# A change to a kernel

A Trainium2 kernel in raw Bass. Each change is traced through the code before it is run; then its result is given, and at the end why.

## The reference

~~~python
import numpy as np
import jax
import jax.numpy as jnp
def _softmax(x, axis=-1):
    return jax.nn.softmax(x, axis=axis)
def _gelu(x):
    return jax.nn.gelu(x, approximate=True)
def _silu(x):
    return jax.nn.silu(x)
def _sigmoid(x):
    return jax.nn.sigmoid(x)
def _layernorm(x, axis=-1, eps=1e-5):
    m = jnp.mean(x, axis=axis, keepdims=True)
    v = jnp.var(x, axis=axis, keepdims=True)
    return (x - m) / jnp.sqrt(v + eps)
def _scatter_add(tgt, idx, src, axis=0):
    return tgt.at[idx].add(src)
def _segment_sum(src, seg, n):
    return jax.ops.segment_sum(src, seg, n)
kernel_name = 'mk_adj_preln_d1_adj_512_4799a3'
def setup_inputs(seed: int = 0):
    np.random.seed(seed)
    _w = jnp.asarray
    def _rec_inputs():
        import jax
        import jax.numpy as jnp
        _gk = jax.random.key(seed)
        x = -0.0002928 + 1 * jax.random.normal(jax.random.fold_in(_gk, 1), (8192, 512), jnp.float32)
        _a = jax.random.bernoulli(jax.random.fold_in(_gk, 2), 0.000488281, (8192, 8192))
        _a = jnp.logical_or(_a, jnp.swapaxes(_a, -1, -2))
        _a = jnp.logical_or(_a, jnp.eye(8192, dtype=bool))
        _af = _a.astype(jnp.float32)
        _af = _af * jax.random.uniform(jax.random.fold_in(_gk, 3), (8192, 8192), jnp.float32, 0.05, 5.41998)
        adj = _af
        return x, adj
    x, adj = _rec_inputs()
    def _L0_gnn_setup():
        import jax, jax.numpy as jnp
        import numpy as np
        N = 8192
        D = 512
        EPS = 1e-12
        key = jax.random.key(seed)
        k1, k2 = jax.random.split(key)
        cur = jax.random.normal(k1, (N, D), dtype=jnp.float32)
        incidence_m = jax.random.normal(k2, (N, N), dtype=jnp.float32)
        return {'cur': cur, 'incidence_m': incidence_m}
    _L0_gnn_all = _L0_gnn_setup()
    _L0_gnn_in = {k: v for k, v in _L0_gnn_all.items() if k in ()}
    del _L0_gnn_all
    return {
        "x": x,
        "adj": adj,
    }
def reference(x, adj):
    import jax
    import jax.numpy as jnp
    def _L0_gnn_ref(cur, incidence_m):
        import jax, jax.numpy as jnp
        import numpy as np
        N = 8192
        D = 512
        EPS = 1e-12
        mask = incidence_m > 0
        head = jax.lax.stop_gradient(mask.astype(incidence_m.dtype))
        head = head / jnp.maximum(jnp.sqrt(jnp.sum(head * head, axis=-1, keepdims=True)), EPS)
        inc = incidence_m + head
        edge_fea = inc @ cur
        edge_degree = jnp.sum(inc, axis=-1, keepdims=True)
        return edge_fea / edge_degree
    h = jnp.maximum(_layernorm(x, axis=-1), 0.0)
    x = x + _L0_gnn_ref(h, adj)
    return x
_drawn_inputs = setup_inputs
def setup_inputs(seed=0):
    import zlib
    import numpy as np
    out = dict(_drawn_inputs(seed))
    spreads = {}
    factors = {}
    for name, (base, spread) in spreads.items():
        noise = np.random.default_rng([zlib.crc32(name.encode()), seed]).standard_normal(out[name].shape)
        drawn = base * np.exp(spread * noise) if base else spread * noise
        out[name] = jnp.asarray(drawn.astype(out[name].dtype))
    for name, factor in factors.items():
        out[name] = (out[name] * factor).astype(out[name].dtype)
    return out
~~~

## The kernel

This version passes the check below. Parts that the changes do not touch are left out, as marked.

~~~python
import concourse.bass as bass
from concourse import mybir
from contextlib import ExitStack
P = 128
def add_graph_layer(nc, x, adj, out):
# ... lines 6 to 11 stand in the diff
    N, D = x.shape
    TILES = N // P
    EPS_NORM = 1e-5
    EPS_HEAD = 1e-12
    SEGS = 8
    SEG = N // SEGS
    CAND = 8 * SEGS
    QUARTERS = 4
    QCOLS = N // QUARTERS
    SEGS_Q = SEGS // QUARTERS
    SLOTS = 24
    BIAS = 128
    TOP = BIAS + N - 1
    OWN = 11
# ... lines 26 to 28 left out
    ROWS = 4
    LN = N // (P * ROWS)
# ... lines 31 to 36 left out
    adj_t = adj.rearrange("(t p) n -> t p n", p=P)
    ctx = ExitStack()
    with ctx:
        def sb(name, shape, dt):
            return ctx.enter_context(nc.sbuf_tensor(name, shape, dt))
        def sem(name):
            return ctx.enter_context(nc.semaphore(name))
# ... lines 44 to 46 left out
        A = sb("adj_tile", [P, 2, N], fp32)
        G = sb("gathered", [P, 2, OWN + 1, D], fp32)
        diag = sb("diag", [P, 2, OWN, P], fp32)
        ident = sb("ident", [P, P], fp32)
        ones = sb("ones", [P, 1], fp32)
        junk = sb("junk", [P, 2, QCOLS], bf16)
        xres = sb("x_residual", [P, 2, D], fp32)
# ... lines 54 to 98 stand in the diff
        badl = sb("bad_list", [1, TILES], fp32)
        badu = sb("bad_list_int", [1, TILES], u32)
        badn = sb("bad_number", [1, 1], fp32)
        badnu = sb("bad_number_int", [1, 1], u32)
# ... lines 103 to 117 left out
        acc = [ctx.enter_context(nc.psum_tensor(f"acc{b}", [P, D], fp32)) for b in range(2)]
        poff = ctx.enter_context(nc.psum_tensor("poff", [P, 512], fp32))
        pspill = ctx.enter_context(nc.psum_tensor("pspill", [P, 512], fp32))
# ... lines 121 to 131 left out
        ln_done = sem("ln_done")
        h_stored = [sem(f"h_stored{b}") for b in range(4)]
        adj_loaded = [[sem(f"adj_loaded{b}{q}") for q in range(QUARTERS)] for b in range(2)]
        x_loaded = [sem(f"x_loaded{b}") for b in range(2)]
# ... lines 136 to 154 stand in the diff
        root_ready = sem("root_ready")
        weigh = sem("weigh")
        inc_ready = sem("inc_ready")
        diag_ready = sem("diag_ready")
        gathered = [[sem(f"gathered{b}{g}") for g in range(len(GROUPS) + 1)] for b in range(2)]
        acc_ready = sem("acc_ready")
        out_ready = sem("out_ready")
# ... lines 162 to 173 left out
        d_mm = sem("d_mm")
        d_out = sem("d_out")
        d_stored = sem("d_stored")
# ... lines 177 to 182 stand in the diff
        def _(sp):
            def ln_load(i, b):
                sp.dma_start(xin[:, b], x_ln[i * 4 + b]).then_inc(ln_loaded[b], 16)
# ... lines 186 to 196 stand in the diff
                sp.dma_start(xres[:, b], x_t[i * 2 + b]).then_inc(x_loaded[b], 16)
            def store_tile(i, b):
                hold(sp, out_ready, i * 2 + b + 1)
                sp.dma_start(out_t[i * 2 + b], osb[:, b]).then_inc(out_stored[b], 16)
            for b in range(4):
                ln_load(0, b)
            def ln_chunks(first, end):
                with sp.Fori(first, end) as i:
# ... lines 205 to 218 stand in the diff
                for b in range(2):
                    load_tile(i, b)
                    store_tile(i - 2, b)
                    hold(sp, out_stored[b], i * 16 - 16)
                    load_x(i - 1, b)
            for b in range(2):
                store_tile(LAST - 1, b)
                sp.wait_ge(out_stored[b], 16 * (TILES // 2 - 1))
# ... lines 227 to 229 left out
            for b in range(2):
                sp.wait_ge(out_stored[b], 16 * (TILES // 2))
            sp.wait_ge(list_ready, 1)
            n = sp.value_load(badnu[0:1, 0:1], min_val=0, max_val=TILES)
            with sp.If(n > 0):
                with sp.Fori(0, n) as j:
                    t = sp.value_load(badu[0:1, bass.ds(j, 1)], min_val=0, max_val=TILES - 1)
                    sp.dma_start(A[:, 0, :], adj_t[t]).then_inc(d_adj, 16)
                    sp.dma_start(xres[:, 0], x_t[t]).then_inc(d_x, 16)
                    for c in range(NCH):
                        if c >= 2:
                            sp.wait_ge(d_mm, j * KB + (c - 1) * HCH)
                        sp.dma_start(G[:, c % 2, 0:HCH, :], h_blk[c]).then_inc(d_h[c % 2], 16)
                    sp.wait_ge(d_out, j + 1)
                    sp.dma_start(out_t[t], osb[:, 0]).then_inc(d_stored, 16)
                    hold(sp, d_stored, j * 16 + 16)
        @block.gpsimd
        def _(pool):
            steps = [0]
            def step(ins):
                steps[0] += 1
                ins.then_inc(const_step, 1)
                pool.wait_ge(const_step, steps[0])
            step(nc.gpsimd.memset(ident[:], 0.0))
            step(nc.gpsimd.affine_select(out=ident[:], in_=ident[:], compare_op=ALU.not_equal, fill=1.0,
                                         base=0, pattern=[[-1, P]], channel_multiplier=1))
            step(nc.gpsimd.memset(ones[:], 1.0))
# ... lines 257 to 263 stand in the diff
                                allow_small_or_imprecise_dtypes=True))
            step(nc.gpsimd.iota(lane[:], pattern=[[1, P]], base=0, channel_multiplier=0,
                                allow_small_or_imprecise_dtypes=True))
            step(nc.gpsimd.iota(pay[:, :, 1], pattern=[[0, SPILL]], base=0, channel_multiplier=1,
                                allow_small_or_imprecise_dtypes=True))
            step(nc.gpsimd.memset(tri[:], 1.0))
            step(nc.gpsimd.affine_select(out=tri[:], in_=tri[:], compare_op=ALU.is_gt, fill=0.0,
                                         base=0, pattern=[[1, P]], channel_multiplier=-1))
            pool.sem_inc(consts_set, 1)
            nc.gpsimd.memset(G[:, 0], 0.0).then_inc(zeroed, 1)
            nc.gpsimd.memset(G[:, 1], 0.0).then_inc(zeroed, 1)
            pool.wait_ge(zeroed, 2)
            for b in range(4):
                pool.wait_ge(h_stored[b], 16 * (LN // 4))
            def gather(b, s, column, done):
                nc.gpsimd.indirect_dma_start(
                    out=G[:, b, s, :], out_offset=None, in_=h[:, :],
                    in_offset=bass.IndirectOffsetOnAxis(ap=column, axis=0),
                    bounds_check=N - 1, oob_is_err=False).then_inc(done, 16)
# ... lines 283 to 292 stand in the diff
                        last.then_inc(onehot_ready, 1)
                    gather(b, s, idx[:, b, s:s + 1], gathered[b][0 if s < GROUPS[0][1] else 1])
                hold(pool, spidx_ready, i * 2 + b + 1)
                gather(b, OWN, spidx[:, b:b + 1], gathered[b][2])
            for b in range(2):
                gather_tile(0, b, first=True)
# ... lines 299 to 302 left out
        def _(act):
            def ln_sqrt(i, b):
                act.wait_ge(ln_var, i * 4 + b + 1)
                nc.scalar.activation(sd[:, b % 2], ve[:, b % 2], ACT.Sqrt).then_inc(ln_root, 1)
            def ln_apply(i, b, first=False):
                act.wait_ge(ln_scaled, i * 4 + b + 1)
                if not first or b >= 2:
                    act.wait_ge(h_stored[(b + 2) % 4], i * 16 + 16 * (b >= 2))
                for j in range(ROWS):
                    last = nc.scalar.activation(hst[:, b % 2, j], xin[:, b, j], ACT.Relu,
                                                bias=nb[:, b % 2, j:j + 1], scale=rs[:, b % 2, j:j + 1])
                last.then_inc(ln_done, 1)
# ... lines 315 to 359 stand in the diff
                with act.Fori(0, n) as j:
                    act.wait_ge(d_count, j + 1)
                    nc.scalar.activation(drt[:], dcnt[:], ACT.Sqrt).then_inc(d_root, 1)
        @block.vector
        def _(dve):
            LNS = ROWS + ROWS + 1
            def ln_chunk(i, b):
                base = i * (4 * LNS) + b * LNS
                p = b % 2
                dve.wait_ge(ln_loaded[b], i * 16 + 16)
                for j in range(ROWS):
                    nc.vector.bn_stats(st[:, p, j], xin[:, b, j]).then_inc(ln_stat, 1)
                for j in range(ROWS):
                    hold(dve, ln_stat, base + j + 1)
                    nc.vector.bn_aggr(mv[:, p, j], st[:, p, j]).then_inc(ln_stat, 1)
                dve.wait_ge(ln_stat, base + 2 * ROWS)
                nc.vector.tensor_scalar(ve[:, p], mv[:, p, :, 1], EPS_NORM, None, ALU.add).then_inc(ln_var, 1)
                dve.wait_ge(ln_root, i * 4 + b + 1)
                nc.vector.reciprocal(rs[:, p], sd[:, p]).then_inc(ln_stat, 1)
                dve.wait_ge(ln_stat, base + LNS)
                nc.vector.scalar_tensor_tensor(out=nb[:, p], in0=mv[:, p, :, 0], scalar=-1.0, in1=rs[:, p],
                                               op0=ALU.mult, op1=ALU.mult).then_inc(ln_scaled, 1)
            for b in range(2):
                ln_chunk(0, b)
# ... lines 384 to 394 stand in the diff
                    hold(dve, adj_loaded[b][g // SEGS_Q], i * 16 + 16)
                nc.vector.max(out=cv[:, b, 8 * g:8 * g + 8],
                              in_=A[:, b, g * SEG:(g + 1) * SEG]).then_inc(vals_found, 1)
            def find_places(i, b, g):
# ... lines 399 to 538 stand in the diff
                    if t:
# ... lines 540 to 580 stand in the diff
            step(nc.vector.tensor_copy(badnu[:], badn[:]))
            step(nc.vector.tensor_tensor(badk[:], badk[:], tnum[:], ALU.mult))
            for r in range(TILES // 8):
                e = slice(8 * r, 8 * r + 8)
                step(nc.vector.max(out=badl[:, e], in_=badk[:]))
                step(nc.vector.match_replace(out=badk[:], in_to_replace=badl[:, e], in_values=badk[:],
                                             imm_value=0.0))
            nc.vector.tensor_scalar(badu[:], badl[:], -1.0, 0.0, ALU.add, ALU.max).then_inc(list_ready, 1)
# ... lines 589 to 591 left out
            with dve.If(n > 0):
                with dve.Fori(0, n) as j:
                    dve.wait_ge(d_adj, j * 16 + 16)
                    nc.vector.tensor_scalar(A[:, 1, :], A[:, 0, :], 0.0, 0.0, ALU.is_gt, ALU.add,
                                            accum_out=dcnt[:]).then_inc(d_count, 1)
# ... lines 597 to 599 left out
                    nc.vector.reciprocal(dhd[:], drc[:]).then_inc(d_step, 1)
                    dve.wait_ge(d_step, j * D_STEPS + 2)
                    nc.vector.scalar_tensor_tensor(out=A[:, 0, :], in0=A[:, 1, :], scalar=dhd[:], in1=A[:, 0, :],
                                                   op0=ALU.mult, op1=ALU.add, accum_out=ddeg[:]).then_inc(d_inc, 1)
                    dve.wait_ge(d_inc, j + 1)
                    nc.vector.reciprocal(drd[:], ddeg[:]).then_inc(d_step, 1)
# ... lines 606 to 613 left out
                    nc.vector.scalar_tensor_tensor(out=osb[:, 0], in0=pdense[:], scalar=drd[:], in1=xres[:, 0],
                                                   op0=ALU.mult, op1=ALU.add).then_inc(d_out, 1)
        @block.tensor
        def _(pe):
# ... lines 618 to 624 stand in the diff
                for k in range(SPILL):
                    last = nc.tensor.matmul(pspill[:, 0:3], onehot[:, k], pay[:, k], start=(k == 0),
                                            stop=(k == SPILL - 1))
                last.then_inc(spill_moved, 1)
# ... lines 629 to 639 stand in the diff
            offsets(0, 0)
            move_spill(0, 0)
            for b in range(2):
                offsets((b + 1) // 2, (b + 1) % 2)
                product(0, b, first=True)
# ... lines 645 to 649 left out
                    product(i, b)
                    move_spill(i1, b1)
            offsets(LAST, 1)
# ... lines 653 to 659 stand in the diff
            with pe.If(n > 0):
                with pe.Fori(0, n) as j:
                    pe.wait_ge(d_inc, j + 1)
                    for k in range(KB + 1):
                        if k < KB:
                            if k >= 2:
                                pe.wait_ge(d_copied, j * KB + k - 1)
                            nc.tensor.transpose(ptr[k % 2][:, 0:P], A[:, 0, k * P:(k + 1) * P],
                                                ident[:]).then_inc(d_tr, 1)
# ... lines 669 to 695 left out
~~~

## The check

Each version is built for the chip and then run in the instruction-level simulator with its race detector on. The run must end, and the outputs must be finite and agree with the reference within bounds. A version can fail by a data race, a semaphore race, a deadlock, NaN or inf, wrong values, a read of memory that it has not written, or a refusal by the build. The simulator fills memory that was never written with NaN and refuses most reads of bytes that still belong to an earlier tile.

## Change 1, to the kernel above

~~~diff
--- before.py
+++ after.py
@@ -6,6 +6,7 @@
     fp32 = mybir.dt.float32
     bf16 = mybir.dt.bfloat16
     u32 = mybir.dt.uint32
+    u16 = mybir.dt.uint16
     ALU = mybir.AluOpType
     ACT = mybir.ActivationFunctionType
     AX = mybir.AxisListType
@@ -54,45 +55,42 @@
         osb = sb("out_tile", [P, 2, D], fp32)
         cv = sb("cand_value", [P, 2, CAND], fp32)
         ci = sb("cand_index", [P, 2, CAND], u32)
-        cpos = sb("cand_positive", [P, CAND], fp32)
-        segtab = sb("segment_key", [P, SEGS], fp32)
-        key0 = sb("key0", [P, CAND], u32)
-        key = sb("key", [P, CAND], u32)
-        khi = sb("key_high", [P, CAND], u32)
-        klo = sb("key_low", [P, CAND], u32)
-        shi = sb("sorted_high", [P, SLOTS], u32)
-        slo = sb("sorted_low", [P, SLOTS], u32)
-        su = sb("slot_rank", [P, SLOTS], u32)
-        sl16 = sb("slot_low16", [P, SLOTS], u32)
+        segtab = sb("segment_top", [P, SEGS], fp32)
+        rank0 = sb("rank_all", [P, CAND], fp32)
+        keys = sb("keys", [P, 2, 2, CAND], u32)
+        srt = sb("sorted_keys", [P, 2, SLOTS], u32)
         idx = sb("slot_column", [P, 2, SLOTS], u32)
         val = sb("slot_value", [P, 2, SLOTS], u32)
         pos = sb("slot_positive", [P, SLOTS], fp32)
-        inc = sb("slot_inc", [P, 2, SLOTS], fp32)
+        inc = sb("slot_inc", [P, SLOTS], fp32)
+        incn = sb("slot_inc_normed", [P, 2, SLOTS], fp32)
         cnt = sb("count", [P, 2], fp32)
-        full = sb("full_segments", [P, 1], fp32)
-        fullf = sb("full_flags", [P, SEGS], fp32)
-        neg = sb("negatives", [P, 2, QUARTERS], fp32)
-        negf = sb("negative_flags", [P, QUARTERS], fp32)
-        negs = sb("negative_count", [P, 1], fp32)
-        over = sb("overfull", [P, 1], fp32)
+        minus_own = sb("minus_own", [P, 1], fp32)
+        sign = sb("cand_sign", [P, 2, CAND], fp32)
+        signf = sb("last_sign", [P, 2, SEGS], fp32)
+        root = sb("root", [P, 2], fp32)
+        rootc = sb("root_clamped", [P, 1], fp32)
+        head = sb("head", [P, 1], fp32)
+        deg = sb("degree", [P, 1], fp32)
+        rdeg = sb("inv_degree", [P, 1], fp32)
+        neg_all = sb("negatives", [P, QUARTERS * TILES], fp32)
+        full_all = sb("full_segments", [P, TILES], fp32)
+        cnt_all = sb("counts", [P, TILES], fp32)
+        late_all = sb("late_spill", [P, TILES], fp32)
+        negf = sb("negative_flags", [P, QUARTERS * TILES], fp32)
+        negs = sb("negative_quarters", [P, TILES], fp32)
+        over = sb("overfull", [P, TILES], fp32)
         slotno = sb("slot_number", [P, SPILL], fp32)
         spillno = sb("spill_number", [P, SPILL], fp32)
         lane = sb("lane_number", [P, P], fp32)
         tri = sb("lanes_before", [P, P], fp32)
-        spilln = sb("spill_count", [P, 1], fp32)
+        spilln = sb("spill_count", [P, 2], fp32)
         miss = sb("spill_miss", [P, SPILL], fp32)
         place = sb("spill_place", [P, SPILL], fp32)
         onehot = sb("spill_onehot", [P, SPILL, P], fp32)
         pay = sb("spill_payload", [P, SPILL, 3], fp32)
         spidx = sb("spill_column", [P, 2], u32)
-        sprow = sb("spill_row_inc", [P, 2], fp32)
         W = sb("spill_matrix", [P, 2, P], fp32)
-        late = sb("spill_overfull", [P, 1], fp32)
-        root = sb("root", [P, 2], fp32)
-        rootc = sb("root_clamped", [P, 1], fp32)
-        head = sb("head", [P, 1], fp32)
-        deg = sb("degree", [P, 1], fp32)
-        rdeg = sb("inv_degree", [P, 2], fp32)
         tnum = sb("tile_number", [1, TILES], fp32)
         badm = sb("bad_rows", [P, TILES], fp32)
         badk = sb("bad_key", [1, TILES], fp32)
@@ -136,19 +134,20 @@
         negs_checked = sem("negs_checked")
         vals_found = sem("vals_found")
         idx_found = sem("idx_found")
-        pack = sem("pack")
-        cols_ready = sem("cols_ready")
         count_ready = sem("count_ready")
+        full_ready = sem("full_ready")
+        halves_ready = sem("halves_ready")
+        rank_step = sem("rank_step")
+        sort = sem("sort")
+        unpacked = sem("unpacked")
         spill_counted = sem("spill_counted")
         spill_offset = sem("spill_offset")
-        flag = sem("flag")
         place_step = sem("place_step")
         place_ready = sem("place_ready")
         pay_ready = sem("pay_ready")
         onehot_ready = sem("onehot_ready")
         spill_moved = sem("spill_moved")
         spidx_ready = sem("spidx_ready")
-        sprow_ready = sem("sprow_ready")
         w_ready = sem("w_ready")
         bad_marked = sem("bad_marked")
         bad_summed = sem("bad_summed")
@@ -177,6 +176,13 @@
         def hold(eng, signal, value):
             eng.wait_ge(signal, value)
             eng.sem_inc(passed, 1)
+        RANKED = 1
+        ROUNDS = SLOTS // 8
+        top = [[2 + 4 * r + half for half in range(2)] for r in range(ROUNDS)]
+        drop = [[4 + 4 * r + half for half in range(2)] for r in range(ROUNDS - 1)]
+        SORT = top[-1][1]
+        def sorted_(i, b, n):
+            return i * (2 * SORT) + (b * SORT + n)
         block = ctx.enter_context(nc.Block())
         LAST = TILES // 2 - 1
         @block.sync
@@ -186,11 +192,10 @@
             def ln_store(i, b):
                 sp.wait_ge(ln_done, i * 4 + b + 1)
                 sp.dma_start(h_ln[i * 4 + b], hst[:, b % 2]).then_inc(h_stored[b], 16)
-            def load_tile(i, b, first=False):
+            def load_tile(i, b):
                 for q in range(QUARTERS):
-                    if not first:
-                        hold(sp, idx_found, i * (2 * SEGS) + (b - 2) * SEGS + (q + 1) * SEGS_Q)
-                        sp.wait_ge(negs_checked, i * (2 * QUARTERS) + (b - 2) * QUARTERS + q + 1)
+                    hold(sp, idx_found, i * (2 * SEGS) + (b - 2) * SEGS + (q + 1) * SEGS_Q)
+                    sp.wait_ge(negs_checked, i * (2 * QUARTERS) + (b - 2) * QUARTERS + q + 1)
                     sp.dma_start(A[:, b, q * QCOLS:(q + 1) * QCOLS],
                                  adj_t[i * 2 + b, :, q * QCOLS:(q + 1) * QCOLS]).then_inc(adj_loaded[b][q], 16)
             def load_x(i, b):
@@ -205,14 +210,21 @@
                     for b in range(4):
                         ln_store(i - 1, b)
                         ln_load(i, b)
+            def load_quarter(b, q):
+                sp.dma_start(A[:, b, q * QCOLS:(q + 1) * QCOLS],
+                             adj_t[b, :, q * QCOLS:(q + 1) * QCOLS]).then_inc(adj_loaded[b][q], 16)
             ln_chunks(1, LN // 8)
-            load_tile(0, 0, first=True)
+            load_quarter(0, 0)
+            for c in range(LN // 2, LN):
+                ln_store(c // 4 - 1, c % 4)
+                ln_load(c // 4, c % 4)
+                if c % 2 == 1 and (c - LN // 2) // 2 + 1 < QUARTERS:
+                    load_quarter(0, (c - LN // 2) // 2 + 1)
             load_x(0, 0)
-            ln_chunks(LN // 8, LN // 4)
-            load_tile(0, 1, first=True)
-            load_x(0, 1)
             for b in range(4):
                 ln_store(LN // 4 - 1, b)
+                load_quarter(1, b)
+            load_x(0, 1)
             for b in range(2):
                 load_tile(1, b)
             with sp.Fori(2, TILES // 2) as i:
@@ -257,7 +269,8 @@
             step(nc.gpsimd.iota(tnum[:], pattern=[[1, TILES]], base=1, channel_multiplier=0,
                                 allow_small_or_imprecise_dtypes=True))
             for s in range(SEGS):
-                step(nc.gpsimd.memset(segtab[:, s:s + 1], float((TOP - SEG * s) * 65536)))
+                step(nc.gpsimd.memset(segtab[:, s:s + 1], float(TOP - SEG * s)))
+            step(nc.gpsimd.memset(minus_own[:], -float(OWN)))
             step(nc.gpsimd.iota(slotno[:], pattern=[[1, SPILL]], base=OWN, channel_multiplier=0,
                                 allow_small_or_imprecise_dtypes=True))
             step(nc.gpsimd.iota(spillno[:], pattern=[[1, SPILL]], base=0, channel_multiplier=0,
@@ -283,10 +296,10 @@
             def gather_tile(i, b, first=False):
                 if not first:
                     pool.wait_ge(acc_ready, i * 2 + b - 1)
-                hold(pool, cols_ready, i * 2 + b + 1)
+                hold(pool, unpacked, i * 6 + b * 3 + 3)
                 for s in range(OWN):
                     if s == 3:
-                        hold(pool, place_ready, i * 2 + b + 1)
+                        hold(pool, place_ready, i * 4 + b * 2 + 2)
                         for k in range(SPILL):
                             last = nc.gpsimd.tensor_scalar(onehot[:, k], lane[:], place[:, k:k + 1], None,
                                                            ALU.is_equal)
@@ -315,45 +328,92 @@
             for b in range(4):
                 ln_sqrt(0, b)
                 ln_apply(0, b, first=True)
-            def ln_chunks(first, end):
-                with act.Fori(first, end) as i:
-                    for b in range(4):
-                        ln_sqrt(i, b)
-                        ln_apply(i, b)
             act.wait_ge(consts_set, 1)
-            def check_tile(i, b, first=False):
-                for q in range(QUARTERS):
-                    if not first or q >= 2:
-                        act.wait_ge(negs_checked, i * (2 * QUARTERS) + b * QUARTERS + q - 1)
-                    act.wait_ge(adj_loaded[b][q], i * 16 + 16)
-                    nc.scalar.activation(junk[:, q % 2], A[:, b, q * QCOLS:(q + 1) * QCOLS], ACT.Relu, scale=-1.0,
-                                         accum_out=neg[:, b, q:q + 1]).then_inc(negs_checked, 1)
+            def check(i, b, q, first=False):
+                if not first:
+                    act.wait_ge(negs_checked, i * (2 * QUARTERS) + b * QUARTERS + q - 1)
+                act.wait_ge(adj_loaded[b][q], i * 16 + 16)
+                nc.scalar.activation(junk[:, q % 2], A[:, b, q * QCOLS:(q + 1) * QCOLS], ACT.Relu, scale=-1.0,
+                                     accum_out=neg_all[:, bass.ds(i * (2 * QUARTERS) + (b * QUARTERS + q), 1)]
+                                     ).then_inc(negs_checked, 1)
+            def keys16(b, half):
+                return keys[:, b, half].bitcast(u16).rearrange("p (c h) -> p c h", h=2)
+            cv16 = [cv[:, b].bitcast(u16).rearrange("p (c h) -> p c h", h=2) for b in range(2)]
+            def heads(i, b, first=False):
+                act.wait_ge(vals_found, i * (2 * SEGS) + (b + 1) * SEGS)
+                if not first:
+                    act.wait_ge(full_ready, i * 4 + b * 2 - 2)
+                nc.scalar.activation(sign[:, b], cv[:, b], ACT.Sign,
+                                     accum_out=cnt[:, b:b + 1]).then_inc(count_ready, 1)
+                for half in range(2):
+                    nc.scalar.activation(keys16(b, half)[:, :, 0], cv16[b][:, :, 1 - half],
+                                         ACT.Copy).then_inc(halves_ready, 1)
+                act.wait_ge(count_ready, i * 2 + b + 1)
+                nc.scalar.activation(spilln[:, b:b + 1], cnt[:, b:b + 1], ACT.Relu,
+                                     bias=minus_own[:]).then_inc(spill_counted, 1)
+                nc.scalar.activation(root[:, b:b + 1], cnt[:, b:b + 1], ACT.Sqrt).then_inc(root_ready, 1)
+                nc.scalar.activation(signf[:, b], cv[:, b, 7::8], ACT.Sign,
+                                     accum_out=full_all[:, bass.ds(i * 2 + b, 1)]).then_inc(full_ready, 1)
+                nc.scalar.activation(cnt_all[:, bass.ds(i * 2 + b, 1)], cnt[:, b:b + 1],
+                                     ACT.Copy).then_inc(full_ready, 1)
+            def unpack(i, b):
+                act.wait_ge(sort, sorted_(i, b, SORT))
+                v16 = val[:, b].bitcast(u16).rearrange("p (s h) -> p s h", h=2)
+                s16 = [srt[:, half].bitcast(u16).rearrange("p (s h) -> p s h", h=2) for half in range(2)]
+                nc.scalar.activation(idx[:, b], s16[0][:, :, 1], ACT.Copy, bias=float(TOP),
+                                     scale=-1.0).then_inc(unpacked, 1)
+                nc.scalar.activation(v16[:, :, 1], s16[0][:, :, 0], ACT.Copy).then_inc(unpacked, 1)
+                nc.scalar.activation(v16[:, :, 0], s16[1][:, :, 0], ACT.Copy).then_inc(unpacked, 1)
+                act.wait_ge(unpacked, i * 6 + b * 3 + 3)
+                nc.scalar.activation(pay[:, :, 0], idx[:, b, OWN:], ACT.Copy).then_inc(pay_ready, 1)
             def diag_tile(i, b, first=False):
                 act.wait_ge(inc_ready, i * 2 + b + 1)
+                nc.scalar.activation(pay[:, :, 2], incn[:, b, OWN:], ACT.Copy).then_inc(pay_ready, 1)
                 if not first:
                     act.wait_ge(acc_ready, i * 2 + b - 1)
                 for lo, hi in GROUPS:
                     for s in range(lo, hi):
-                        last = nc.scalar.activation(diag[:, b, s], ident[:], ACT.Copy, scale=inc[:, b, s:s + 1])
+                        last = nc.scalar.activation(diag[:, b, s], ident[:], ACT.Copy, scale=incn[:, b, s:s + 1])
                     last.then_inc(diag_ready, 1)
-            def root_tile(i, b):
-                act.wait_ge(count_ready, i * 2 + b + 1)
-                nc.scalar.activation(root[:, b:b + 1], cnt[:, b:b + 1], ACT.Sqrt).then_inc(root_ready, 1)
-            ln_chunks(1, LN // 8)
-            check_tile(0, 0, first=True)
-            ln_chunks(LN // 8, LN // 4)
-            root_tile(0, 0)
-            check_tile(0, 1)
-            diag_tile(0, 0, first=True)
-            with act.Fori(1, TILES // 2) as i:
-                root_tile(i - 1, 1)
-                check_tile(i, 0)
-                diag_tile(i - 1, 1)
-                root_tile(i, 0)
-                check_tile(i, 1)
-                diag_tile(i, 0)
-            root_tile(LAST, 1)
-            diag_tile(LAST, 1)
+            def spill_columns(i, b):
+                act.wait_ge(spill_moved, i * 2 + b + 1)
+                nc.scalar.activation(spidx[:, b:b + 1], pspill[:, 0:1], ACT.Copy).then_inc(spidx_ready, 1)
+            def finish_tile(i, b):
+                act.wait_ge(acc_ready, i * 2 + b + 1)
+                nc.scalar.activation(osb[:, b], acc[b][:], ACT.Copy).then_inc(out_ready, 1)
+            def period(t, t1, t2, first=False):
+                if t:
+                    for q in range(QUARTERS):
+                        check(*t, q, first=False)
+                if t2:
+                    spill_columns(*t2)
+                if t:
+                    heads(*t, first=first)
+                if t1:
+                    unpack(*t1)
+                    diag_tile(*t1, first=not t2 or t2 is True)
+                if t2:
+                    finish_tile(*t2)
+            with act.Fori(1, LN // 8) as i:
+                for b in range(4):
+                    ln_sqrt(i, b)
+                    ln_apply(i, b)
+            for c in range(LN // 2, LN):
+                ln_sqrt(c // 4, c % 4)
+                ln_apply(c // 4, c % 4)
+                if c % 2 == 1:
+                    q = (c - LN // 2) // 2
+                    check(0, 0, q, first=q < 2)
+            heads(0, 0, first=True)
+            period((0, 1), (0, 0), None, first=True)
+            period((1, 0), (0, 1), (0, 0))
+            period((1, 1), (1, 0), (0, 1))
+            with act.Fori(2, TILES // 2) as i:
+                period((i, 0), (i - 1, 1), (i - 1, 0))
+                period((i, 1), (i, 0), (i - 1, 1))
+            period(None, (LAST, 1), (LAST, 0))
+            spill_columns(LAST, 1)
+            finish_tile(LAST, 1)
             act.wait_ge(list_ready, 1)
             n = act.value_load(badnu[0:1, 0:1], min_val=0, max_val=TILES)
             with act.If(n > 0):
@@ -384,11 +444,6 @@
             for b in range(2, 4):
                 dve.wait_ge(ln_done, b - 1)
                 ln_chunk(0, b)
-            def ln_chunks(first, end):
-                with dve.Fori(first, end) as i:
-                    for b in range(4):
-                        dve.wait_ge(ln_done, i * 4 + b - 1)
-                        ln_chunk(i, b)
             dve.wait_ge(consts_set, 1)
             def find_values(i, b, g):
                 if g % SEGS_Q == 0:
@@ -399,140 +454,80 @@
                 hold(dve, vals_found, i * (2 * SEGS) + b * SEGS + g + 1)
                 nc.vector.max_index(out=ci[:, b, 8 * g:8 * g + 8], in_max=cv[:, b, 8 * g:8 * g + 8],
                                     in_values=A[:, b, g * SEG:(g + 1) * SEG]).then_inc(idx_found, 1)
-            FULL, KEY0, KEY, HIGH, LOW = 1, 2, 3, 4, 5
-            ROUNDS = SLOTS // 8
-            top_high = [6 + 4 * r for r in range(ROUNDS)]
-            top_low = [7 + 4 * r for r in range(ROUNDS)]
-            drop_high = [8 + 4 * r for r in range(ROUNDS - 1)]
-            drop_low = [9 + 4 * r for r in range(ROUNDS - 1)]
-            RANK = top_low[-1] + 1
-            LOW16 = RANK + 1
-            VALUE = LOW16 + 1
-            PACK = VALUE
-            khf, klf = khi[:].bitcast(fp32), klo[:].bitcast(fp32)
-            shf, slf = shi[:].bitcast(fp32), slo[:].bitcast(fp32)
-            def packed(i, b, n):
-                return i * (2 * PACK) + b * PACK + n
-            def count(i, b):
-                nc.vector.tensor_scalar(cpos[:], cv[:, b], 0.0, 0.0, ALU.is_gt, ALU.add,
-                                        accum_out=cnt[:, b:b + 1]).then_inc(count_ready, 1)
-                nc.vector.tensor_scalar(fullf[:], cv[:, b, 7::8], 0.0, 0.0, ALU.is_gt, ALU.add,
-                                        accum_out=full[:]).then_inc(pack, 1)
+            def rank_all(i, b):
                 dve.wait_ge(idx_found, i * (2 * SEGS) + (b + 1) * SEGS)
                 nc.vector.scalar_tensor_tensor(
-                    out=key0[:].rearrange("p (s e) -> p s e", e=8),
+                    out=rank0[:].rearrange("p (s e) -> p s e", e=8),
                     in0=ci[:, b].rearrange("p (s e) -> p s e", e=8),
-                    scalar=-65536.0, in1=segtab[:].unsqueeze(2).broadcast_to([P, SEGS, 8]),
-                    op0=ALU.mult, op1=ALU.add).then_inc(pack, 1)
-            def make_key(i, b):
-                dve.wait_ge(count_ready, i * 2 + b + 1)
-                nc.vector.tensor_scalar(spilln[:], cnt[:, b:b + 1], -float(OWN), 0.0, ALU.add,
-                                        ALU.max).then_inc(spill_counted, 1)
-                dve.wait_ge(pack, packed(i, b, KEY0))
-                nc.vector.tensor_tensor(key[:], key0[:], cpos[:], ALU.mult).then_inc(pack, 1)
-            def add_halves(i, b):
-                cvu = cv[:, b].bitcast(u32)
-                dve.wait_ge(pack, packed(i, b, KEY))
-                nc.vector.scalar_tensor_tensor(out=khi[:], in0=cvu, scalar=16, in1=key[:],
-                                               op0=ALU.logical_shift_right, op1=ALU.bitwise_or).then_inc(pack, 1)
-                nc.vector.scalar_tensor_tensor(out=klo[:], in0=cvu, scalar=65535, in1=key[:],
-                                               op0=ALU.bitwise_and, op1=ALU.bitwise_or).then_inc(pack, 1)
+                    scalar=-1.0, in1=segtab[:].unsqueeze(2).broadcast_to([P, SEGS, 8]),
+                    op0=ALU.mult, op1=ALU.add).then_inc(rank_step, 1)
+            def rank_keys(i, b):
+                dve.wait_ge(rank_step, i * 2 + b + 1)
+                dve.wait_ge(halves_ready, i * 4 + b * 2 + 2)
+                k16 = keys[:, b].bitcast(u16).rearrange("p l (c h) -> p l c h", h=2)
+                nc.vector.scalar_tensor_tensor(
+                    out=k16[:, :, :, 1], in0=cv[:, b].unsqueeze(1).broadcast_to([P, 2, CAND]), scalar=0.0,
+                    in1=rank0[:].unsqueeze(1).broadcast_to([P, 2, CAND]),
+                    op0=ALU.is_gt, op1=ALU.mult).then_inc(sort, 1)
             def take_top(i, b, r):
-                e = slice(8 * r, 8 * r + 8)
-                hold(dve, pack, packed(i, b, drop_high[r - 1] if r else HIGH))
-                nc.vector.max(out=shf[:, e], in_=khf).then_inc(pack, 1)
-                hold(dve, pack, packed(i, b, drop_low[r - 1] if r else LOW))
-                nc.vector.max(out=slf[:, e], in_=klf).then_inc(pack, 1)
+                for half in range(2):
+                    hold(dve, sort, sorted_(i, b, drop[r - 1][half] if r else RANKED))
+                    nc.vector.max(out=srt[:, half, 8 * r:8 * r + 8].bitcast(fp32),
+                                  in_=keys[:, b, half].bitcast(fp32)).then_inc(sort, 1)
             def drop_top(i, b, r):
-                e = slice(8 * r, 8 * r + 8)
-                hold(dve, pack, packed(i, b, top_high[r]))
-                nc.vector.match_replace(out=khf, in_to_replace=shf[:, e], in_values=khf,
-                                        imm_value=0.0).then_inc(pack, 1)
-                hold(dve, pack, packed(i, b, top_low[r]))
-                nc.vector.match_replace(out=klf, in_to_replace=slf[:, e], in_values=klf,
-                                        imm_value=0.0).then_inc(pack, 1)
-            def split_keys(i, b):
-                dve.wait_ge(pack, packed(i, b, top_high[-1]))
-                nc.vector.tensor_scalar(su[:], shi[:], 16, None, ALU.logical_shift_right).then_inc(pack, 1)
-                dve.wait_ge(pack, packed(i, b, top_low[-1]))
-                nc.vector.tensor_scalar(sl16[:], slo[:], 65535, None, ALU.bitwise_and).then_inc(pack, 1)
-            def unpack(i, b):
-                dve.wait_ge(pack, packed(i, b, RANK))
-                nc.vector.tensor_scalar(idx[:, b], su[:], -1.0, float(TOP), ALU.mult, ALU.add).then_inc(cols_ready, 1)
-                dve.wait_ge(pack, packed(i, b, LOW16))
-                nc.vector.scalar_tensor_tensor(out=val[:, b], in0=shi[:], scalar=16, in1=sl16[:],
-                                               op0=ALU.logical_shift_left, op1=ALU.bitwise_or).then_inc(pack, 1)
-            WEIGH = 4
+                for half in range(2):
+                    k = keys[:, b, half].bitcast(fp32)
+                    hold(dve, sort, sorted_(i, b, top[r][half]))
+                    nc.vector.match_replace(out=k, in_to_replace=srt[:, half, 8 * r:8 * r + 8].bitcast(fp32),
+                                            in_values=k, imm_value=0.0).then_inc(sort, 1)
+            WEIGH = 5
             def weigh_1(i, b):
-                dve.wait_ge(pack, packed(i, b, VALUE))
+                dve.wait_ge(unpacked, i * 6 + b * 3 + 3)
                 nc.vector.tensor_scalar(pos[:], val[:, b].bitcast(fp32), 0.0, None, ALU.is_gt).then_inc(weigh, 1)
                 dve.wait_ge(root_ready, i * 2 + b + 1)
                 nc.vector.tensor_scalar(rootc[:], root[:, b:b + 1], EPS_HEAD, None, ALU.max).then_inc(weigh, 1)
             def weigh_2(i, b):
-                dve.wait_ge(weigh, i * (2 * WEIGH) + b * WEIGH + 2)
+                dve.wait_ge(weigh, i * (2 * WEIGH) + (b * WEIGH + 2))
                 nc.vector.reciprocal(head[:], rootc[:]).then_inc(weigh, 1)
             def weigh_3(i, b):
-                dve.wait_ge(weigh, i * (2 * WEIGH) + b * WEIGH + 3)
-                nc.vector.scalar_tensor_tensor(out=inc[:, b], in0=pos[:], scalar=head[:], in1=val[:, b].bitcast(fp32),
-                                               op0=ALU.mult, op1=ALU.add, accum_out=deg[:]).then_inc(inc_ready, 1)
+                dve.wait_ge(weigh, i * (2 * WEIGH) + (b * WEIGH + 3))
+                nc.vector.scalar_tensor_tensor(out=inc[:], in0=pos[:], scalar=head[:], in1=val[:, b].bitcast(fp32),
+                                               op0=ALU.mult, op1=ALU.add, accum_out=deg[:]).then_inc(weigh, 1)
             def weigh_4(i, b):
-                dve.wait_ge(inc_ready, i * 2 + b + 1)
-                nc.vector.reciprocal(rdeg[:, b:b + 1], deg[:]).then_inc(weigh, 1)
-                nc.vector.tensor_copy(pay[:, :, 2], inc[:, b, OWN:]).then_inc(pay_ready, 1)
+                dve.wait_ge(weigh, i * (2 * WEIGH) + (b * WEIGH + 4))
+                nc.vector.reciprocal(rdeg[:], deg[:]).then_inc(weigh, 1)
+            def weigh_5(i, b):
+                dve.wait_ge(weigh, i * (2 * WEIGH) + (b * WEIGH + 5))
+                nc.vector.tensor_scalar(incn[:, b], inc[:], rdeg[:], None, ALU.mult).then_inc(inc_ready, 1)
             def place_1(i, b):
+                dve.wait_ge(count_ready, i * 2 + b + 1)
                 nc.vector.tensor_scalar(miss[:], slotno[:], cnt[:, b:b + 1], FAR,
                                         ALU.is_ge, ALU.mult).then_inc(place_step, 1)
             def place_2(i, b):
                 dve.wait_ge(spill_offset, i * 2 + b + 1)
+                nc.vector.tensor_scalar(late_all[:, bass.ds(i * 2 + b, 1)], spilln[:, b:b + 1], poff[:, 0:1],
+                                        float(P) + 0.5, ALU.add, ALU.is_gt).then_inc(place_ready, 1)
                 dve.wait_ge(place_step, i * 2 + b + 1)
                 nc.vector.scalar_tensor_tensor(out=place[:], in0=spillno[:], scalar=poff[:, 0:1], in1=miss[:],
                                                op0=ALU.add, op1=ALU.add).then_inc(place_ready, 1)
-                dve.wait_ge(cols_ready, i * 2 + b + 1)
-                nc.vector.tensor_copy(pay[:, :, 0], idx[:, b, OWN:]).then_inc(pay_ready, 1)
-            FLAG = 3
-            def flag_1(i, b):
-                dve.wait_ge(negs_checked, i * (2 * QUARTERS) + (b + 1) * QUARTERS)
-                nc.vector.tensor_scalar(negf[:], neg[:, b], 0.0, 0.0, ALU.not_equal, ALU.add,
-                                        accum_out=negs[:]).then_inc(flag, 1)
-                nc.vector.tensor_scalar(over[:], cnt[:, b:b + 1], float(SLOTS), full[:],
-                                        ALU.is_gt, ALU.add).then_inc(flag, 1)
-                nc.vector.tensor_scalar(late[:], spilln[:], poff[:, 0:1], float(P) + 0.5,
-                                        ALU.add, ALU.is_gt).then_inc(flag, 1)
-            def flag_2(i, b):
-                dve.wait_ge(flag, i * (2 * FLAG) + (b + 1) * FLAG)
-                nc.vector.scalar_tensor_tensor(out=badm[:, bass.ds(i * 2 + b, 1)], in0=over[:], scalar=negs[:],
-                                               in1=late[:], op0=ALU.add, op1=ALU.add).then_inc(bad_marked, 1)
-            def spill_tile(i, b):
+            def spill_matrix(i, b):
                 dve.wait_ge(spill_moved, i * 2 + b + 1)
-                nc.vector.tensor_copy(spidx[:, b:b + 1], pspill[:, 0:1]).then_inc(spidx_ready, 1)
-                nc.vector.tensor_copy(sprow[:], pspill[:, 1:3]).then_inc(sprow_ready, 1)
-            def spill_matrix(i, b):
-                dve.wait_ge(sprow_ready, i * 2 + b + 1)
-                nc.vector.tensor_scalar(W[:, b], lane[:], sprow[:, 0:1], sprow[:, 1:2],
+                nc.vector.tensor_scalar(W[:, b], lane[:], pspill[:, 1:2], pspill[:, 2:3],
                                         ALU.is_equal, ALU.mult).then_inc(w_ready, 1)
-            def finish_tile(i, b):
-                dve.wait_ge(acc_ready, i * 2 + b + 1)
-                dve.wait_ge(weigh, i * (2 * WEIGH) + (b + 1) * WEIGH)
-                dve.wait_ge(x_loaded[b], i * 16 + 16)
-                nc.vector.scalar_tensor_tensor(out=osb[:, b], in0=acc[b][:], scalar=rdeg[:, b:b + 1],
-                                               in1=xres[:, b], op0=ALU.mult, op1=ALU.add).then_inc(out_ready, 1)
             def period(t, t1, t2):
                 for g in range(SEGS):
                     if t:
                         find_values(*t, g)
                     if t1:
                         if g == 0:
-                            count(*t1)
+                            rank_all(*t1)
                         if g == 1:
-                            make_key(*t1)
-                        if g == 2:
-                            add_halves(*t1)
-                        if g >= 3 and g % 2 == 1:
-                            take_top(*t1, (g - 3) // 2)
-                        if g >= 3 and g % 2 == 0:
-                            drop_top(*t1, (g - 3) // 2)
-                    if t2 and g == 6:
-                        spill_tile(*t2)
+                            rank_keys(*t1)
+                            place_1(*t1)
+                        if g >= 2 and g < 7 and g % 2 == 0:
+                            take_top(*t1, (g - 2) // 2)
+                        if g >= 2 and g < 6 and g % 2 == 1:
+                            drop_top(*t1, (g - 2) // 2)
                     if t2 and g == 7:
                         spill_matrix(*t2)
                 for g in range(SEGS):
@@ -540,41 +535,48 @@
                         find_places(*t, g)
                     if t1:
                         if g == 0:
-                            split_keys(*t1)
+                            weigh_1(*t1)
+                            place_2(*t1)
                         if g == 1:
-                            unpack(*t1)
+                            weigh_2(*t1)
                         if g == 2:
-                            weigh_1(*t1)
-                            place_1(*t1)
+                            weigh_3(*t1)
                         if g == 3:
-                            weigh_2(*t1)
-                            place_2(*t1)
+                            weigh_4(*t1)
                         if g == 4:
-                            weigh_3(*t1)
-                        if g == 5:
-                            weigh_4(*t1)
-                        if g == 6:
-                            flag_1(*t1)
-                        if g == 7:
-                            flag_2(*t1)
-                if t2:
-                    finish_tile(*t2)
-            ln_chunks(1, LN // 8)
-            period((0, 0), None, None)
-            ln_chunks(LN // 8, LN // 4)
+                            weigh_5(*t1)
+            with dve.Fori(1, LN // 8) as i:
+                for b in range(4):
+                    dve.wait_ge(ln_done, i * 4 + b - 1)
+                    ln_chunk(i, b)
+            for c in range(LN // 2, LN):
+                dve.wait_ge(ln_done, c - 1)
+                ln_chunk(c // 4, c % 4)
+                find_values(0, 0, c - LN // 2)
+                if c > LN // 2:
+                    find_places(0, 0, c - LN // 2 - 1)
+            find_places(0, 0, SEGS - 1)
             period((0, 1), (0, 0), None)
             with dve.Fori(1, TILES // 2) as i:
                 period((i, 0), (i - 1, 1), (i - 1, 0))
                 period((i, 1), (i, 0), (i - 1, 1))
             period(None, (LAST, 1), (LAST, 0))
-            spill_tile(LAST, 1)
             spill_matrix(LAST, 1)
-            finish_tile(LAST, 1)
             steps = [0]
             def step(ins):
                 steps[0] += 1
                 ins.then_inc(list_step, 1)
                 dve.wait_ge(list_step, steps[0])
+            dve.wait_ge(negs_checked, TILES * QUARTERS)
+            step(nc.vector.tensor_scalar(negf[:], neg_all[:], 0.0, None, ALU.not_equal))
+            step(nc.vector.tensor_reduce(negs[:], negf[:].rearrange("p (t q) -> p t q", q=QUARTERS),
+                                         axis=AX.X, op=ALU.add))
+            dve.wait_ge(full_ready, TILES * 2)
+            step(nc.vector.scalar_tensor_tensor(out=over[:], in0=cnt_all[:], scalar=float(SLOTS), in1=full_all[:],
+                                                op0=ALU.is_gt, op1=ALU.add))
+            step(nc.vector.tensor_tensor(over[:], over[:], negs[:], ALU.add))
+            dve.wait_ge(place_ready, TILES * 2)
+            nc.vector.tensor_tensor(badm[:], over[:], late_all[:], ALU.add).then_inc(bad_marked, 1)
             dve.wait_ge(bad_summed, 1)
             step(nc.vector.tensor_scalar(badk[:], poff[0:1, 0:TILES], 0.0, 0.0, ALU.is_gt, ALU.add,
                                          accum_out=badn[:]))
@@ -618,7 +620,7 @@
             pe.wait_ge(consts_set, 1)
             def offsets(i, b):
                 pe.wait_ge(spill_counted, i * 2 + b + 1)
-                nc.tensor.matmul(poff[:, 0:1], tri[:], spilln[:], start=True, stop=True).then_inc(spill_offset, 1)
+                nc.tensor.matmul(poff[:, 0:1], tri[:], spilln[:, b:b + 1], start=True, stop=True).then_inc(spill_offset, 1)
             def move_spill(i, b):
                 pe.wait_ge(pay_ready, i * 4 + b * 2 + 2)
                 pe.wait_ge(onehot_ready, i * 2 + b + 1)
@@ -629,11 +631,13 @@
             def product(i, b, first=False):
                 if not first:
                     pe.wait_ge(out_ready, i * 2 + b - 1)
+                pe.wait_ge(x_loaded[b], i * 16 + 16)
+                nc.tensor.matmul(acc[b][:], ident[:], xres[:, b], start=True, stop=False)
                 for g, (lo, hi) in enumerate(GROUPS):
                     pe.wait_ge(diag_ready, i * (2 * len(GROUPS)) + b * len(GROUPS) + g + 1)
                     pe.wait_ge(gathered[b][g], i * (16 * (hi - lo)) + 16 * (hi - lo))
                     for s in range(lo, hi):
-                        nc.tensor.matmul(acc[b][:], diag[:, b, s], G[:, b, s], start=(s == 0), stop=False)
+                        nc.tensor.matmul(acc[b][:], diag[:, b, s], G[:, b, s], start=False, stop=False)
                 pe.wait_ge(w_ready, i * 2 + b + 1)
                 pe.wait_ge(gathered[b][len(GROUPS)], i * 16 + 16)
                 nc.tensor.matmul(acc[b][:], W[:, b], G[:, b, OWN], start=False, stop=True).then_inc(acc_ready, 1)
@@ -653,7 +657,7 @@
             product(LAST, 0)
             move_spill(LAST, 1)
             product(LAST, 1)
-            pe.wait_ge(bad_marked, TILES)
+            pe.wait_ge(bad_marked, 1)
             nc.tensor.matmul(poff[0:1, 0:TILES], ones[:], badm[:], start=True, stop=True).then_inc(bad_summed, 1)
             pe.wait_ge(list_ready, 1)
             n = pe.value_load(badnu[0:1, 0:1], min_val=0, max_val=TILES)
~~~

### Trace

1. Hunks in order.
   - A `u16` name is added. SBUF key buffers become `rank0`, `keys[P,2,2,64]` and `srt[P,2,24]`; `incn` is added. Flags become per-tile columns `neg_all`, `full_all`, `cnt_all` and `late_all`.
   - Semaphores `pack`, `cols_ready`, `flag` and `sprow_ready` go; `full_ready`, `halves_ready`, `rank_step`, `sort` and `unpacked` come.
   - SP interleaves tile 0's and 1's quarters with the last eight layernorm chunks.
   - Pool waits on `unpacked` and on doubled `place_ready`.
   - ACT takes over counting, value halves, unpacking, payload copies, `spidx` and the output copy.
   - DVE keeps max/index, ranks, sort, weights and `W`, and marks bad rows once at the end.
   - PE adds `ident @ xres` into `acc`, reads `spilln[:, b:b+1]`, and waits `bad_marked` 1.

2. Space. Growth is 5680 added minus 1972 removed, about 3.7 KB per partition. Printed buffers: A 65536, G 49152, diag 11264, junk 8192, xres and osb 8192, and about 18 KB of small ones. `xin`, `hst` and the dense buffers are in lines left out, so a total cannot be formed; no overflow is shown.

3. Sort counts. `rank_keys` gives 1; each `take_top` and `drop_top` gives 2. `top` = [2,3],[6,7],[10,11] and `drop` = [4,5],[8,9], so `SORT` = 11. By hand: rank 1, tops 2 and 3, drops wait 2 and 3 and give 4 and 5, tops wait 4 and 5. Tile 1 starts at 11 and tile 2 at 22. All increments are on DVE, so each wait has one meaning.

4. Key values. `rank0` = `TOP - SEG*s - ci`, from 128 to 8319. Shifted 16 bits up, 128 is 0x00800000, the smallest normal float, and 8319 is 0x207F0000, finite. Both halves carry the same unique rank, so they sort alike. A zero candidate has rank 0 and key 0; its column becomes 8319, above `N - 1`, and the gather drops it. Its weight is 0 and G was zeroed. Values below 65536 survive the fp32 path of ACT exactly.

5. Are the two writers of `keys` ordered? ACT writes the low u16; `rank_keys` waits `halves_ready, i*4 + b*2 + 2` before writing the high u16. For reuse, `heads(t)` follows `unpack(t-2)` on ACT, which waited `sort` at 11 for t-2, after every read and replacement.

6. Does `find_values(t+2)` overwrite `cv[b]` while `signf(t)` reads it? `weigh_1(t)` waits `unpacked` for t, and `unpack(t)` follows `heads(t)` in ACT's strict FIFO. The loop then reaches t+2 later, so that is closed. The same wait protects the single `srt` against the next `take_top`.

7. ACT buffers. `heads(t)` waits `full_ready` 2t-2, covering tile t-2's `cnt`, `spilln`, `root`, `sign` and `signf` writes. DVE and PE readers of t-2 finish before `vals_found` for t: `place_2` waits `spill_offset`, which covers the matmul on `spilln`.

8. `poff` is suspicious: `spill_counted` now comes from ACT, no longer after DVE's reads of `poff`. On PE, the printed prologue puts `offsets(t+1)` after `move_spill(t)`, which waits `onehot_ready`. Pool gives that after `place_ready` 2t+2, which is after both DVE reads. The steady loop's `offsets` line is left out; the printed tail keeps the order.

9. `pay`, `place`, `onehot` and `pspill` are single. `unpack(t)` writes `pay` after `spill_columns(t-1)` waited `spill_moved`. `place_2(t)` follows `spill_matrix(t-1)`, which waits the same signal. `move_spill(t)` needs `pay_ready` (after ACT's `pspill` read) and `onehot_ready` (after DVE's), so PE cannot overwrite `pspill` early.

10. Two readers of one bank: `spidx[:, b:b + 1], pspill[:, 0:1]` on ACT and `W[:, b], lane[:], pspill[:, 1:2]` on DVE both wait only `spill_moved`. Nothing orders them. The Trainium skill (PSUM page) says ACT and DVE reads of one bank and quadrant in the same cycle collide, reads against reads included. No bytes are written by either, so by the byte rule it is no race; by the bank rule it is exposed. DVE reaches its read at segment 7; ACT reaches its own after four quarter checks. Whether the detector treats two reads as a conflict is not shown.

11. `finish_tile` on ACT lost its waits on `weigh` and `x_loaded`. Is `osb[b]` free? PE waits `x_loaded[b], i * 16 + 16` before the product; SP issues that load only after `out_stored[b]` of the preceding tile in the slot. `acc_ready` carries this to ACT. `xres` is reloaded after that store too, hence after PE's read. `weigh` is not needed, because `incn` is already divided by the degree.

12. `acc`: the identity matmul has `start=True`, later ones `start=False`, and `out_ready` of t-2 is awaited first. The sum is x plus normalized weights times h, the reference. Writing `W[b]` for t waits `spill_moved(t)`, issued by PE after `product(t-1)` and so after `product(t-2)`.

13. `idx[b]` and `spidx[b]` are read by gathers. ACT rewrites them after `finish_tile(t-2)`, whose `acc_ready` follows PE's waits on every `gathered` semaphore.

14. Weights: `WEIGH` = 5: two from `weigh_1`, one each from 2, 3 and 4; `weigh_5` waits 5. ACT's earlier diag reads of `incn[b]` precede `unpacked(t)`.

15. Startup. `LN` = 16, so c runs 8 to 15. SP issues quarter 0 first, then 1, 2, 3 after c = 9, 11, 13; each store waits `ln_done` c-3. DVE needs them at c = 8, 10, 12, 14 and ACT at 9, 11, 13, 15. `ln_apply` at c = 14 needs chunk 12's store, which SP issues after `ln_done` 13. No cycle.

16. Middle period T. `spill_columns(T-2)` needs ACT and DVE work of period T-1, plus `product(T-3)`, whose `W` and `spidx` come in T-1. `place_2(T-1)` needs `offsets` after `move_spill(T-2)`, available. `finish_tile(T-2)` needs `W` from DVE's first half and `spidx` given earlier on ACT. The last call with t = None still runs T-1 and T-2 work.

17. Tail: `negs_checked` reaches 256, `full_ready` 128 and `place_ready` 128. All 64 columns are written before being summed, and `bad_marked` is raised once, as PE now expects.

18. Weighing: counts, values, first writes and progress all close. The riskiest new access is the pair of unordered `pspill` reads in step 10; PE's next write is closed by the waits in `move_spill`. With no conflicting write and no certain fault, a pass is forecast, with a bank conflict as the main alternative.

Verdict before the run: it passes the check (chance of passing: 64 in 100).

### Result

The version failed with a data race.

~~~text
PsumBankConflict: PSUM bank conflict (core 0): DVE READ(pspill) and the earlier Activation READ(pspill) both use PSUM bank 3, partitions 0-31, and nothing orders them: the earlier instruction is Activation instruction #123 and engine DVE is only synchronized with Activation instructions through #107.
Prior Instruction I-906 : ACT Activation wait:S[spill_moved]>=1 out=[dt.uint32@spill_column_set:[[2, 128], [1, 1]]] in=[dt.float32@pspill_set:[[512, 128], [1, 1]], 0, 1, 0] func=ActivationFunctionType.Copy  update:S[spidx_ready]++1
Current Instruction I-1864 : DVE TensorScalarPtr wait:S[spill_moved]>=R[DVE_tmp_1861] out=[dt.float32@spill_matrix_set:[[256, 128], [1, 128]]] in=[dt.float32@lane_number_set:[[128, 128], [1, 128]], dt.float32@pspill_set+1:[[512, 128], [1, 1]], dt.float32@pspill_set+2:[[512, 128], [1, 1]]] op0=AluOpType.is_equal reverse0=False op1=AluOpType.mult reverse1=False apply_transpose=False is_tensor_scalar_addr=False is_scalar_tensor_tensor=False is_tensor_tensor_scan=False negate_second_output=False  update:S[w_ready]++1
~~~

## Trying a fix

Step 10 found this fault: Activation #123 (I-906, `spidx`) and DVE I-1864 (`W`) both read `pspill`, bank 3, after only `spill_moved`. DVE knows Activation through #107. `spidx_ready`, raised by the ACT read, supplies the missing order when `spill_matrix` waits for it.

~~~diff
--- before.py
+++ after.py
@@ -512,5 +512,5 @@
                                                op0=ALU.add, op1=ALU.add).then_inc(place_ready, 1)
             def spill_matrix(i, b):
-                dve.wait_ge(spill_moved, i * 2 + b + 1)
+                dve.wait_ge(spidx_ready, i * 2 + b + 1)
                 nc.vector.tensor_scalar(W[:, b], lane[:], pspill[:, 1:2], pspill[:, 2:3],
                                         ALU.is_equal, ALU.mult).then_inc(w_ready, 1)
~~~

`spidx_ready` rises once per tile after ACT's read, which itself followed `spill_moved`, so PE, ACT and DVE are chained on the bank. The new risk is a cycle: ACT reaches `spill_columns` after four checks that need only loaded quarters and earlier tiles, so none appears. The tail call is served likewise. Counts and space stay the same. A second hidden fault remains the main doubt, since the simulator stopped early. Chance of passing: 79 in 100.

The patched version passed the check.

The run confirms that `spidx_ready` removes the reported conflict and that no other fault shows in the simulator; the patched version was not run on a chip. The patch cures the fault by fixing the order of the two reads: DVE now also waits for ACT to reach its read, which in a middle period stands after the four checks of a later tile. The forecast's checks "that need only loaded quarters and earlier tiles" also wait, from quarter 2 on, for `negs_checked` of the same tile, raised by ACT itself.

## Why change 1 failed

The deciding rule is one of bank and quadrant, not of bytes: the Trainium skill's PSUM page counts a ScalarE read against a VectorE read, and measures error 1004 and mostly wrong data when they overlap. Whether these short reads overlap on a chip is not shown. Before the change `spill_tile` made DVE the only reader, copying columns 1 and 2 into `sprow`.

The trace in hindsight. Step 10 found the exact pair and wrote "Nothing orders them"; step 18 then set it aside with "With no conflicting write and no certain fault, a pass is forecast". The missing order was already established, and the cited page counts reads against reads. Only the detector's treatment of two reads was open, so that page should have turned the forecast towards a failure. DVE's segment 7 and ACT's four quarter checks are places in two programs, not an order.

Step 9's closure of PE's next write to `pspill` holds, but it protects the readers against PE, not ACT and DVE against each other. Steps 3, 5, 15 and 17 hold on recount, and the patched version's pass bears out the forecast that the rest of the change closes under this check.

To carry over. When a change moves one of two PSUM reads from one engine to another, check that a semaphore wait, or a chain of them, puts one read after the end of the other whenever they share a bank and quadrant, even if both only read and the columns differ.
